# Gated cross-attention block followed by a ternary-weight gated feed-forward block

A Trainium2 kernel in raw Bass, and a series of changes to it. Each change is traced through the code, then its result is given.

The kernel runs a software pipeline over B batch items: every engine walks a list of 32 ticks, `PLAN` (the vector engine a copy with three kinds of step one tick later), whose entries name a step and an item offset, so that projections of one item, attention of the one before and the feed-forward of an earlier one overlap. The tensor engine fills the PSUM buffers `psA`, `psS`, `psO` and `psC`, and the scalar and vector engines empty them, splitting values into high and low 16-bit halves for the next matmuls. The gpsimd engine does SBUF subtractions and normalisation helpers, and the sync engine issues the DMAs. Semaphores counted per item (`a_filled`, `a_free`, `p_done`, `o_filled`, `c_free_v` and others) order each buffer's writer and readers, and `before` computes which earlier use must be released before a PSUM bank is written again. In the first iterations the steps of `W_STEPS`, which load, scale and round the feed-forward weights to ternary values, are interleaved with the pipeline.

## The inputs

The reference program's inputs, by name, type and shape:

~~~text
x: float32 [32, 128, 512]
ctx_2048: float32 [32, 128, 512]
g_xattn: float32 [1]
g_ffn: float32 [1]
L0_xattn_Wq: float32 [512, 128]
L0_xattn_Wkv: float32 [1024, 128]
L0_xattn_Wout: float32 [128, 512]
L0_xattn_bout: float32 [128]
L0_ffn_w_gate: float32 [2048, 512]
L0_ffn_w_up: float32 [2048, 512]
L0_ffn_w_down: float32 [512, 2048]
~~~

## The kernel

This version passes the check below. Parts that the changes do not touch are left out, as marked.

~~~python
import concourse.bass as bass
from concourse import mybir
from contextlib import ExitStack
F32 = mybir.dt.float32
F16 = mybir.dt.float16
BF16 = mybir.dt.bfloat16
F8 = mybir.dt.float8e4
ALU = mybir.AluOpType
ACT = mybir.ActivationFunctionType
AX = mybir.AxisListType
def gated_cross_attention_and_bitlinear_ffn(
    nc, x, ctx, g_xattn, g_ffn, WqT, WkvT, WoutT, bout, w_gateT, w_upT, w_downT, hadamard, eye, y
):
    B, C, N = x.shape
    HID = WqT.shape[1]
    D = 64
    H = HID // D
    NP = H // 2
    NT = N // 128
    FF = w_gateT.shape[1]
    FC = FF // 128
    FS = FF // 512
    LN_EPS = 1e-5
    Q_EPS = 1e-5
    MAGIC = 1536.0
    EXP_SHIFT = 8.0
    cm = ExitStack()
    with cm:
        def sb(name, shape, dt):
            return cm.enter_context(nc.sbuf_tensor(name, shape, dt))
        def pb(name, shape, dt):
            return cm.enter_context(nc.psum_tensor(name, shape, dt))
        def sem(name):
            return cm.enter_context(nc.semaphore(name))
# ... lines 35 to 73 left out
        P = sb("P", [128, 2, 2 * N], F32)
        P_hl = sb("P_hl", [128, 2, 2, NT, N], F16)
        rsum = sb("rsum", [128, NT], F32)
        O = sb("O", [128, NT, HID], F32)
        OT = sb("OT", [128, 2, NP, N], F16)
# ... lines 79 to 85 left out
        xq = sb("xq", [128, N], F16)
        xqT = sb("xqT", [128, NT, 128], BF16)
        cs = sb("cs", [128, 8 + FS], F32)
        th = sb("th", [128, 2, 512], F32)
        hb = sb("hb", [128, 2, FF], F32)
        hT = sb("hT", [128, 2, FF], F16)
        hq = hb[:, 0, 0:FF // 2].bitcast(F16)
        hqT = hT[:, 0, :].bitcast(BF16).rearrange("p (a t) -> p a t", a=FC)
        yo = z[:, 1, :]
        A_BANKS, S_BANKS = 3, 1
        psA = pb("psA", [128, A_BANKS, 512], F32)
        psS = pb("psS", [128, S_BANKS, 512], F32)
        psO = pb("psO", [128, 2, 512], F32)
        psC = pb("psC", [128, 2, 512], F32)
        consts_in, attn_w_in = sem("consts_in"), sem("attn_w_in")
        had_copied = sem("had_copied")
        attn_w_split = sem("attn_w_split")
        raw_in = [sem("raw_in_0"), sem("raw_in_1"), sem("raw_in_2")]
        raw_summed, raw_rounded, abs_done = sem("raw_summed"), sem("raw_rounded"), sem("abs_done")
        w_chain = sem("w_chain")
        w_rowsum, w_sum = sem("w_rowsum"), sem("w_sum")
# ... lines 107 to 137 left out
        A_ORDER = [("q", 0), ("k", 0)]
# ... lines 139 to 145 left out
        A_USES = len(A_ORDER)
        S_USES = H * NT
        HALF = H * NT // 2
        O_ORDER = []
# ... lines 150 to 154 left out
        O_USES = len(O_ORDER)
        C_ORDER = [("zT", 0), ("had", 0), ("xqT", 0)]
# ... lines 157 to 162 left out
        C_USES = len(C_ORDER)
        SCALAR_FREES = ("had", "had2")
        C_FREES_A = sum(name in SCALAR_FREES for name, _ in C_ORDER)
        C_FREES_V = C_USES - C_FREES_A - 1
        A_CHAIN, C_CHAIN = 2, 13
        FLY = 4
        def at(eng, s, per, n, k):
            v = n * per + k
            if isinstance(v, int):
                if v > 0:
                    eng.wait_ge(s, v)
                return
            eng.wait_ge(s, v)
        def before(u, uses, banks=2):
            return (0, u - banks) if u >= banks else (-1, max(v for v in range(uses) if v % banks == u % banks))
        def o_use(name, i):
            return O_ORDER.index((name, i))
        def c_use(name, i):
            return C_ORDER.index((name, i))
        def c_free_count(u):
            if u == C_USES - 1:
                return y_done, 1, 1
            mine = C_ORDER[u][0] in SCALAR_FREES
            count = sum((name in SCALAR_FREES) == mine for name, _ in C_ORDER[:u + 1])
            return (c_free_a, C_FREES_A, count) if mine else (c_free_v, C_FREES_V, count)
        def a_use(name, i):
            return A_ORDER.index((name, i))
        LAST_PROJECTION = max(u for u, (name, _) in enumerate(A_ORDER) if name in "qkv")
        def max_head(i):
            return 2 * (i // (2 * NT)) + i % 2
        def max_tile(i):
            return i // 2 % NT
        LOADS = [(m, piece) for m in range(3) for piece in (0, 1, 2, 3, 0)]
        W_STEPS = [("w_load", 0), ("w_load", 1), ("w_load", 2)]
# ... lines 197 to 203 left out
        TICKS = H * NT
        PV_LAG = 6
        PLAN = [[] for _ in range(TICKS)]
        for k in range(TICKS):
            PLAN[k].append((0, "b_s", (k // NT, k % NT)))
            j = (k - PV_LAG) % TICKS
            offset = 0 if k >= PV_LAG else -1
            PLAN[k].append((offset, "b_pv", (j // NT, j % NT)))
            if j % NT == NT - 1 and j // NT % 2 == 0 and j // NT:
                PLAN[k].append((offset, "b_oT", j // NT // 2 - 1))
        PLAN[PV_LAG - 1].append((-1, "b_oT", NP - 1))
        PLAN[PV_LAG].insert(1, (-1, "b_out", 0))
        PLAN[PV_LAG + 1].append((0, "b_xb", 0))
        PLAN[0].append((0, "a_heads", 1))
        PLAN[1].append((0, "a_maxrow", 1))
        PLAN[PV_LAG + 3].append((2, "a_load", 0))
        for i, (name, j) in enumerate(A_ORDER[:-1]):
            step = {"max": "a_max", "row": "a_maxrow"}.get(name, "a_proj")
            PLAN[2 + i * (TICKS - 2) // (A_USES - 1)].append((1, step, (name, j) if step == "a_proj" else j))
        PLAN[17].append((1, "a_heads", 0))
        PLAN[30].append((2, "a_norm", 0))
        C_START = PV_LAG + 1
        for k, name, i in ([(0, "c_norm", 0), (3, "c_zT", 0), (4, "c_had", 0), (6, "c_xqT", 0)]
                           + [(7 + s, "c_gu", s) for s in range(FS)]
                           + [(11, "c_fly", 0), (12, "c_fly", 1), (14, "c_fly", 2), (15, "c_fly", 3)]
                           + [(17, "c_hT", 0), (18, "c_hT", 1), (19, "c_had2", 0), (19, "c_hT", 2),
                              (20, "c_had2", 1), (20, "c_hT", 3), (21, "c_had2", 2), (22, "c_had2", 3), (23, "c_hq", 0)]
                           + [(26 + q // 2, "c_hqT", q) for q in range(FS)] + [(29, "c_down", 0)]):
            k += C_START
            PLAN[k % TICKS].insert(len(PLAN[k % TICKS]), (-1 - k // TICKS, name, i))
        def delayed(names):
            plan = [[x for x in tick if x[1] not in names] for tick in PLAN]
            for k, tick in enumerate(PLAN):
                late = [x for x in tick if x[1] in names]
                if k + 1 == TICKS:
                    late = [(offset - 1, name, i) for offset, name, i in late]
                plan[(k + 1) % TICKS][0:0] = late
            return plan
        def run(eng, steps_of, plan=PLAN):
            def iteration(t, parity, check):
                for k, tick in enumerate(plan):
                    for offset, name, i in tick:
                        if name in steps_of and (not check or 0 <= t + offset < B):
                            steps_of[name](t + offset, (parity + offset) % 2, i)
                    if check and t in (-1, 0):
                        part = (t + 1) * TICKS + k
                        for name, i in W_STEPS[part * len(W_STEPS) // (2 * TICKS):(part + 1) * len(W_STEPS) // (2 * TICKS)]:
                            if name in steps_of:
                                steps_of[name](i)
            for t in range(-2, 4):
                iteration(t, t % 2, True)
            with eng.Fori(4, B - 3, 2) as t:
                iteration(t, 0, False)
                iteration(t + 1, 1, False)
            for t in range(B - 2, B + 2):
                iteration(t, t % 2, True)
        def butterfly(s):
            w = 128 << s
            a = hb[:, s % 2, :].rearrange("p (g two w) -> p g two w", two=2, w=w)
            o = hb[:, 1 - s % 2, :].rearrange("p (g two w) -> p g two w", two=2, w=w)
            return a, o
        def butterfly_waits(eng, n, s):
            if s == 0:
                at(eng, c_free_v, C_FREES_V, n, c_free_count(c_use("up", FS - 1))[2])
                at(eng, hq_done, 1, n, 0)
            else:
                at(eng, fly_v, FLY, n, s)
                at(eng, fly_p, FLY, n, s)
        def projected(u):
            return sum(name in "qkv" for name, _ in A_ORDER[:u + 1])
        def halves_of(tile, par):
            name, i = tile
            if name == "v":
                return v_hi[:, par, i, :, 0:D], v_lo[:, par, i, :, :]
            part = 0 if name == "q" else 2
            return qk[:, part, i, :], qk[:, part + 1, i, :]
        def shaped_as(dst, bank):
            return bank if len(dst.shape) == 2 else bank.rearrange("p (h d) -> p h d", h=H)
        block = cm.enter_context(nc.Block())
        attn_raw = P[:, :, :].rearrange("p a b -> p (a b)")
        raw = [hb[:, 0, :], hb[:, 1, :], hT[:, :, :].rearrange("p a f -> p (a f)").bitcast(F32)]
        raw_abs = z[:, :, :].rearrange("p a n -> p (a n)").bitcast(F16)
        w_below = th[:, :, :].rearrange("p a f -> p (a f)").bitcast(BF16)
        TERNARY = [(w_gateT, wg_t), (w_upT, wu_t), (w_downT, wd_t)]
        def piece_of(w, m, piece):
            kk = FF // TERNARY[m][1].shape[2]
            return w[:, piece * kk:(piece + 1) * kk, :]
        @block.sync
        def _(sp):
            for dst, src in ((eye32[:], eye), (th[:, 0, 0:128], hadamard),
                             (gates[:, 0:1], g_xattn.unsqueeze(0).to_broadcast([128, 1])),
                             (gates[:, 1:2], g_ffn.unsqueeze(0).to_broadcast([128, 1])),
                             (bo[:, 0:1], bout.unsqueeze(1))):
                sp.dma_start(dst, src).then_inc(consts_in, 16)
            sp.dma_start(attn_raw[:, 0:HID], WqT).then_inc(attn_w_in, 16)
            sp.dma_start(attn_raw[:, HID:3 * HID], WkvT).then_inc(attn_w_in, 16)
            sp.dma_start(attn_raw[:, 3 * HID:3 * HID + NP * C].rearrange("p (a c) -> p a c", a=NP),
                         WoutT.rearrange("(a p) c -> p a c", p=128)).then_inc(attn_w_in, 16)
            def w_load(i):
                m, piece = LOADS[i]
                w, t = TERNARY[m]
                if i >= 3:
                    before_m, j = divmod(i - 3, 5)
                    if j == 0:
                        sp.wait_ge(raw_summed, before_m + 1)
                    else:
                        sp.wait_ge(raw_rounded, 4 * before_m + j)
                sp.dma_start(raw[i % 3].rearrange("p (a f) -> p a f", f=t.shape[2]),
                             piece_of(w.rearrange("(a p) f -> p a f", p=128), m, piece)).then_inc(raw_in[i % 3], 16)
            def a_load(n, par, _):
                at(sp, xb_done, 1, n, -1)
                sp.dma_start(xt[:, par, :], x[n]).then_inc(x_in, 16)
                at(sp, a_lo, 2, n, 0)
                sp.dma_start(ct[:], ctx[n]).then_inc(ctx_in, 16)
            def a_heads(n, par, g):
                at(sp, a_free, A_USES, n, a_use("k", 2 * g + 1) + 1)
                sp.sem_inc(passed, 1)
                at(sp, s_filled, S_USES, n, (g + 1) * HALF - S_USES)
                pairs = slice(g * NP // 2, (g + 1) * NP // 2)
                for odd in range(2):
                    heads = slice(4 * g + odd, 4 * g + odd + 3, 2)
                    own = slice(D * odd, D * odd + D)
                    for part, dst in ((2, k1[0:D, heads, :]), (3, k1[D:2 * D, heads, :]), (0, q1[0:D, heads, :]),
                                      (0, q1[D:2 * D, heads, :]), (2, k2[0:D, heads, :]), (1, q2[0:D, heads, :])):
                        sp.dma_start(dst, qk[own, part, pairs, :]).then_inc(heads_in[g], 16)
            def a_maxrow(n, par, g):
                at(sp, a_free, A_USES, n, a_use("row", g) + 1)
                sp.sem_inc(passed, 1)
                at(sp, s_filled, S_USES, n, (g + 1) * HALF - S_USES)
                sp.dma_start(q2[D:D + 1, 4 * g:4 * g + 4, :], max_row[:, g, :]).then_inc(max_in[g], 16)
            def c_down(n, par, _):
                at(sp, y_done, 1, n, 1)
                sp.dma_start(y[n], yo).then_inc(out_done, 16)
            run(sp, dict(w_load=w_load, a_load=a_load, a_heads=a_heads, a_maxrow=a_maxrow, c_down=c_down))
            sp.wait_ge(out_done, 16 * B)
        @block.gpsimd
        def _(pool):
            G = nc.gpsimd
            G.memset(minus_half[:], -0.5).then_inc(half_done, 1)
            G.memset(ln_eps[:], LN_EPS).then_inc(half_done, 1)
            pool.wait_ge(half_done, 2)
            def a_norm(n, par, _):
                at(pool, a_chain, A_CHAIN, n, 2)
                G.tensor_tensor(a_rs[:, 0:1], a_mv[:, 1:2], ln_eps[:], ALU.add).then_inc(a_var, 1)
                at(pool, a_var, 1, n, 1)
                at(pool, a_hi, 3, n, 0)
                G.tensor_tensor(a_rs[:, 1:2], a_rs[:, 0:1], minus_half[:], ALU.pow).then_inc(a_rstd, 1)
                at(pool, a_filled, A_USES, n, LAST_PROJECTION + 1 - A_USES)
                at(pool, a_hi, 3, n, 2)
                G.tensor_tensor(x_hl[:, 1, :], xn[:], x_hl[:, 0, :], ALU.subtract).then_inc(a_lo, 1)
                at(pool, a_hi, 3, n, 3)
                G.tensor_tensor(c_hl[:, 1, :], ct[:], c_hl[:, 0, :], ALU.subtract).then_inc(a_lo, 1)
            def b_xb(n, par, _):
                at(pool, o_free, O_USES, n, 0)
                at(pool, x_in, 16, n, 16)
                G.tensor_tensor(xb[:], xt[:, par, :], bo[:, 1:2].to_broadcast([128, N]), ALU.add).then_inc(xb_done, 1)
            def c_norm(n, par, _):
                at(pool, c_chain, C_CHAIN, n, 2)
                G.tensor_tensor(c_rs[:, 0:1], c_mv[:, 1:2], ln_eps[:], ALU.add).then_inc(c_var, 1)
                at(pool, c_var, 1, n, 1)
                G.tensor_tensor(c_rs[:, 1:2], c_rs[:, 0:1], minus_half[:], ALU.pow).then_inc(c_rstd, 1)
                at(pool, c_chain, C_CHAIN, n, 3)
                at(pool, out_done, 16, n, 0)
                for stage in range(2):
                    w = 128 << stage
                    a = z[:, stage, :].rearrange("p (g two w) -> p g two w", two=2, w=w)
                    o = z[:, 1 - stage, :].rearrange("p (g two w) -> p g two w", two=2, w=w)
                    if stage:
                        at(pool, z_chain, 4, n, 2)
                    G.tensor_tensor(o[:, :, 0, :], a[:, :, 0, :], a[:, :, 1, :], ALU.add).then_inc(z_chain, 1)
                    G.tensor_tensor(o[:, :, 1, :], a[:, :, 0, :], a[:, :, 1, :], ALU.subtract).then_inc(z_chain, 1)
            def c_fly(n, par, s):
                butterfly_waits(pool, n, s)
                a, o = butterfly(s)
                G.tensor_tensor(o[:, :, 1, :], a[:, :, 0, :], a[:, :, 1, :], ALU.subtract).then_inc(fly_p, 1)
            def b_s(n, par, hj):
                h, jt = hj
                if jt % 2 == 0:
                    return
                c = (h * NT + jt) // 2
                off, last = (0, h - 2) if h >= 2 else (-1, H + h - 2)
                at(pool, o_filled, O_USES, n, off * O_USES + o_use("pv", last) + 1)
                at(pool, p_hi, S_USES // 2, n, c + 1)
                part = slice(jt - 1, jt + 1)
                G.tensor_tensor(P_hl[:, h % 2, 1, part, :], P[:, c % 2, :].rearrange("p (t i) -> p t i", t=2),
                                P_hl[:, h % 2, 0, part, :], ALU.subtract).then_inc(p_lo, 1)
            pool.wait_ge(tb_done, 1)
            run(pool, dict(b_s=b_s, a_norm=a_norm, b_xb=b_xb, c_norm=c_norm, c_fly=c_fly))
        @block.vector
        def _(dve):
            V = nc.vector
            V.memset(ones32[:], 1.0).then_inc(ones_done, 1)
            V.memset(shift[:], EXP_SHIFT).then_inc(ones_done, 1)
            V.memset(magic[:], MAGIC).then_inc(ones_done, 1)
            V.memset(k2[D:D + 1, :, :], 1.0).then_inc(ones_done, 1)
            V.memset(v_hi[:, :, :, :, D:D + 1].rearrange("p a t h o -> p (a t h) o"), 1.0).then_inc(ones_done, 1)
            dve.wait_ge(consts_in, 16 * 5)
# ... lines 401 to 403 left out
            def link(ins):
                links[0] += 1
                ins.then_inc(w_chain, 1)
                dve.wait_ge(w_chain, links[0])
# ... lines 408 to 414 left out
            link(V.tensor_tensor(wqkv_lo[:], w_in, wqkv_hi[:], ALU.subtract))
            V.tensor_tensor(wo_lo, wo_in, wo_hi, ALU.subtract).then_inc(attn_w_split, 1)
            dve.wait_ge(tanh_done, 1)
            V.tensor_tensor(bo[:, 1:2], bo[:, 0:1], tg[:, 0:1], ALU.mult).then_inc(tb_done, 1)
            dve.wait_ge(tb_done, 1)
            dve.wait_ge(had_copied, 1)
            def w_scale(m):
                dve.wait_ge(abs_done, 4 * (m + 1))
                V.tensor_reduce(ws[:, 12:13], w_abs_sum[:], AX.X, ALU.add).then_inc(w_rowsum, 1)
                dve.wait_ge(w_sum, m + 1)
                link(V.tensor_scalar(ws[:, m:m + 1], psC[:, 0, 0:1], 1.0 / (N * FF), Q_EPS, ALU.mult, ALU.max))
                link(V.tensor_scalar(ws[:, 4 + m:5 + m], ws[:, m:m + 1], 0.5, None, ALU.mult))
                link(V.tensor_scalar(ws[:, 8 + m:9 + m], ws[:, m:m + 1], -0.5, None, ALU.mult))
            def w_round(i):
# ... lines 429 to 432 left out
                V.scalar_tensor_tensor(t, raw[i % 3], ws[:, 4 + m:5 + m], w_below, ALU.is_gt,
                                       ALU.subtract, saturate=False).then_inc(raw_rounded, 1)
                dve.wait_ge(raw_rounded, 4 * m + i % 5)
            def w_finish(_):
                link(V.tensor_scalar(ws[:, 4:7], ws[:, 0:3], 1.0 / 127.0, None, ALU.mult))
                V.tensor_tensor(ws[:, 7:8], ws[:, 6:7], tg[:, 1:2], ALU.mult).then_inc(w_ready, 1)
                dve.wait_ge(w_ready, 1)
# ... lines 440 to 448 left out
                at(dve, a_hi, 3, n, 1)
                at(dve, a_filled, A_USES, n, LAST_PROJECTION + 1 - A_USES)
                V.tensor_copy(x_hl[:, 0, :], xn[:]).then_inc(a_hi, 1)
                at(dve, ctx_in, 16, n, 16)
                V.tensor_copy(c_hl[:, 0, :], ct[:]).then_inc(a_hi, 1)
            def a_proj(n, par, tile):
                u = A_ORDER.index(tile)
                at(dve, a_split_hi, 3 * NT, n, projected(u))
                hi, lo = halves_of(tile, par)
                V.tensor_tensor(lo, shaped_as(lo, psA[:, u % A_BANKS, :]), hi, ALU.subtract).then_inc(a_free, 1)
            def a_max(n, par, i):
                h, it, u = max_head(i), max_tile(i), a_use("max", i)
                if i % HALF == 0:
                    at(dve, a_filled, A_USES, n, a_use("row", i // HALF) + 1 - A_USES)
                at(dve, a_filled, A_USES, n, u + 1)
                V.tensor_reduce(neg_max[:, h, it:it + 1], psA[:, u % A_BANKS, :], AX.X, ALU.max,
                                negate=True).then_inc(a_free, 1)
            def a_maxrow(n, par, g):
                u = a_use("row", g)
                at(dve, a_filled, A_USES, n, u + 1)
                at(dve, max_in[g], 16, n, 0)
                V.tensor_copy(max_row[:, g, :], psA[0:4 * NT, u % A_BANKS, 0:64].bitcast(F16)).then_inc(a_free, 1)
            def b_pv(n, par, hi):
                h, it = hi
                if it != NT - 1:
                    return
                u = o_use("pv", h)
                at(dve, o_filled, O_USES, n, u + 1)
                o = psO[:, u % 2, 0:NT * (D + 1)].rearrange("p (t d) -> p t d", t=NT)
                at(dve, o_free, O_USES, n, u)
                V.reciprocal(rsum[:].unsqueeze(2), o[:, :, D:D + 1]).then_inc(o_rsum, 1)
                at(dve, o_rsum, H, n, h + 1)
                if h % 2 == 0:
                    at(dve, o_filled, O_USES, n, o_use("oT", h // 2) + 1 - O_USES)
                V.tensor_tensor(O[:, :, h * D:(h + 1) * D], o[:, :, 0:D],
                                rsum[:].unsqueeze(2).to_broadcast([128, NT, D]), ALU.mult).then_inc(o_free, 1)
            def b_oT(n, par, p):
                at(dve, o_hi, NP, n, p + 1)
                V.tensor_tensor(OT[:, 1, p, :], psO[:, o_use("oT", p) % 2, :], OT[:, 0, p, :],
                                ALU.subtract).then_inc(o_free, 1)
            def b_out(n, par, _):
                at(dve, o_filled, O_USES, n, O_USES)
                at(dve, xb_done, 1, n, 1)
                at(dve, y_done, 1, n, 0)
                V.scalar_tensor_tensor(y1[:], psO[:, (O_USES - 1) % 2, :], tg[:, 0:1], xb[:], ALU.mult,
                                       ALU.add).then_inc(o_free, 1)
            def c_norm(n, par, _):
                at(dve, o_free, O_USES, n, O_USES)
                V.bn_stats(c_stat[:], y1[:]).then_inc(c_chain, 1)
# ... lines 498 to 502 left out
                V.tensor_scalar(z[:, 0, :], y1[:], c_mv[:, 0:1], c_rs[:, 1:2], ALU.subtract,
                                ALU.mult).then_inc(c_chain, 1)
            def c_zT(n, par, _):
                at(dve, c_hi, 1 + FS, n, 1)
                V.tensor_tensor(zT[:, 1, :], psC[:, c_use("zT", 0) % 2, :], zT[:, 0, :],
                                ALU.subtract).then_inc(c_free_v, 1)
            def c_had(n, par, _):
                u = c_use("had", 0)
                at(dve, c_filled, C_USES, n, u + 1)
                V.tensor_reduce(cs[:, 0:1], psC[:, u % 2, :], AX.X, ALU.max,
                                apply_absolute_value=True).then_inc(c_chain, 1)
                at(dve, c_chain, C_CHAIN, n, 4)
                V.tensor_scalar(cs[:, 1:2], cs[:, 0:1], float(N) ** -0.5, Q_EPS, ALU.mult,
                                ALU.max).then_inc(c_chain, 1)
                at(dve, c_chain, C_CHAIN, n, 5)
                V.reciprocal(cs[:, 2:3], cs[:, 1:2]).then_inc(c_chain, 1)
# ... lines 519 to 522 left out
                V.tensor_tensor(cs[:, 6:7], cs[:, 4:5], cs[:, 5:6], ALU.mult).then_inc(xq_scale, 1)
            def c_xqT(n, par, _):
                u = c_use("xqT", 0)
                at(dve, c_filled, C_USES, n, u + 1)
                V.tensor_scalar(xqT[:, :, :].rearrange("p a t -> p (a t)"), psC[:, u % 2, 0:N // 2].bitcast(F16),
                                MAGIC, None, ALU.subtract).then_inc(c_free_v, 1)
            def c_gu(n, par, s):
                g, u = c_use("gate", s), c_use("up", s)
                at(dve, th_done, FS, n, s + 1)
# ... lines 532 to 536 left out
                V.scalar_tensor_tensor(hb[:, 0, 512 * s:512 * s + 512], th[:, 1, :], cs[:, 6:7], psC[:, u % 2, :],
                                       ALU.mult, ALU.mult).then_inc(c_free_v, 1)
            def c_fly(n, par, s):
                butterfly_waits(dve, n, s)
                a, o = butterfly(s)
                V.tensor_tensor(o[:, :, 0, :], a[:, :, 0, :], a[:, :, 1, :], ALU.add).then_inc(fly_v, 1)
            def c_hT(n, par, q):
                at(dve, c_hi, 1 + FS, n, 2 + q)
                fl = slice(512 * q, 512 * q + 512)
                V.tensor_tensor(hT[:, 1, fl], psC[:, c_use("hT", q) % 2, :], hT[:, 0, fl],
                                ALU.subtract).then_inc(c_free_v, 1)
            def c_had2(n, par, q):
                at(dve, c_free_a, C_FREES_A, n, c_free_count(c_use("had2", q))[2])
                V.tensor_reduce(cs[:, 8 + q:9 + q], hb[:, 1, 512 * q:512 * q + 512], AX.X, ALU.max,
                                apply_absolute_value=True).then_inc(f2_max, 1)
            def c_hq(n, par, _):
                at(dve, f2_max, FS, n, FS)
                V.tensor_reduce(cs[:, 0:1], cs[:, 8:8 + FS], AX.X, ALU.max).then_inc(c_chain, 1)
                at(dve, c_chain, C_CHAIN, n, 9)
                V.tensor_scalar(cs[:, 1:2], cs[:, 0:1], 128.0 ** -0.5, Q_EPS, ALU.mult, ALU.max).then_inc(c_chain, 1)
                at(dve, c_chain, C_CHAIN, n, 10)
                V.reciprocal(cs[:, 2:3], cs[:, 1:2]).then_inc(c_chain, 1)
# ... lines 559 to 563 left out
                V.tensor_scalar(hq, hb[:, 1, :], cs[:, 3:4], MAGIC, ALU.mult, ALU.add).then_inc(hq_done, 1)
            def c_hqT(n, par, q):
                u = c_use("hqT", q)
                at(dve, c_filled, C_USES, n, u + 1)
                V.tensor_scalar(hqT[:, 4 * q:4 * q + 4, :].rearrange("p a t -> p (a t)"),
                                psC[:, u % 2, 0:256].bitcast(F16), MAGIC, None, ALU.subtract).then_inc(c_free_v, 1)
            def c_down(n, par, _):
                at(dve, c_filled, C_USES, n, C_USES)
                at(dve, out_done, 16, n, 0)
                V.scalar_tensor_tensor(yo, psC[:, (C_USES - 1) % 2, :], cs[:, 7:8], y1[:], ALU.mult,
                                       ALU.add).then_inc(y_done, 1)
            run(dve, dict(w_scale=w_scale, w_round=w_round, w_ready=w_finish, a_norm=a_norm, a_proj=a_proj, a_max=a_max, a_maxrow=a_maxrow, b_pv=b_pv, b_oT=b_oT,
                          b_out=b_out, c_norm=c_norm, c_zT=c_zT, c_had=c_had, c_xqT=c_xqT, c_gu=c_gu, c_fly=c_fly,
                          c_hT=c_hT, c_had2=c_had2, c_hq=c_hq, c_hqT=c_hqT, c_down=c_down),
                plan=delayed(("a_proj", "a_max", "a_maxrow")))
        @block.scalar
        def _(act):
            S = nc.scalar
            act.wait_ge(consts_in, 16 * 5)
            S.activation(tg[:], gates[:], ACT.Tanh).then_inc(tanh_done, 1)
            act.wait_ge(ones_done, 6)
            def w_abs(i):
                m, piece = LOADS[i]
                act.wait_ge(raw_in[i % 3], 16 * (i // 3 + 1))
                if piece == 0:
                    act.wait_ge(had_copied, 1)
                    if m:
                        act.wait_ge(w_rowsum, m)
                S.activation(raw_abs[:], raw[i % 3], ACT.Abs, accum_out=w_abs_sum[:, piece:piece + 1]).then_inc(abs_done, 1)
                act.wait_ge(abs_done, 4 * m + piece + 1)
                if piece == 0:
                    S.copy(w_seen[:], w_abs_sum[:, 0:1]).then_inc(raw_summed, 1)
            def a_proj(n, par, tile):
                u = A_ORDER.index(tile)
                at(act, a_filled, A_USES, n, u + 1)
                name, i = tile
                if name == "q":
                    if i % 2 == 0:
                        at(act, heads_in[i // 2], 16 * 12, n, 0)
                elif name == "v" and i == 0:
                    at(act, o_filled, O_USES, n, o_use("pv", H - 1) + 1 - 2 * O_USES)
                hi, _ = halves_of(tile, par)
                S.copy(hi, shaped_as(hi, psA[:, u % A_BANKS, :])).then_inc(a_split_hi, 1)
            def b_s(n, par, hj):
                h, jt = hj
                u = h * NT + jt
                c = u // 2
                at(act, s_filled, S_USES, n, u + 1)
                if jt % 2 == 0:
                    at(act, p_lo, S_USES // 2, n, c - 1)
                S.activation(P[:, c % 2, (jt % 2) * N:(jt % 2 + 1) * N], psS[:, u % S_BANKS, :], ACT.Exp,
                             bias=shift[:]).then_inc(p_done, 1)
                if jt % 2:
                    off, last = (0, h - 2) if h >= 2 else (-1, H + h - 2)
                    at(act, o_filled, O_USES, n, off * O_USES + o_use("pv", last) + 1)
                    at(act, p_done, S_USES, n, u + 1)
                    S.copy(P_hl[:, h % 2, 0, jt - 1:jt + 1, :],
                           P[:, c % 2, :].rearrange("p (t i) -> p t i", t=2)).then_inc(p_hi, 1)
            def b_oT(n, par, p):
                u = o_use("oT", p)
                at(act, o_filled, O_USES, n, u + 1)
                at(act, o_filled, O_USES, n, 0)
                S.copy(OT[:, 0, p, :], psO[:, u % 2, :]).then_inc(o_hi, 1)
            def c_zT(n, par, _):
                at(act, c_filled, C_USES, n, c_use("zT", 0) + 1)
                S.copy(zT[:, 0, :], psC[:, c_use("zT", 0) % 2, :]).then_inc(c_hi, 1)
            def c_had(n, par, _):
                at(act, xq_scale, 2, n, 1)
                S.activation(xq[:], psC[:, c_use("had", 0) % 2, :], ACT.Identity, bias=magic[:],
                             scale=cs[:, 3:4]).then_inc(c_free_a, 1)
            def c_gu(n, par, s):
                g = c_use("gate", s)
                at(act, c_filled, C_USES, n, g + 1)
                at(act, c_free_v, C_FREES_V, n, c_free_count(g)[2] - 1)
                S.activation(th[:, 0, :], psC[:, g % 2, :], ACT.Tanh, scale=cs[:, 4:5]).then_inc(th_done, 1)
            def c_hT(n, par, q):
                u = c_use("hT", q)
                at(act, c_filled, C_USES, n, u + 1)
                S.copy(hT[:, 0, 512 * q:512 * q + 512], psC[:, u % 2, :]).then_inc(c_hi, 1)
            def c_had2(n, par, q):
                u = c_use("had2", q)
                at(act, c_filled, C_USES, n, u + 1)
                S.copy(hb[:, 1, 512 * q:512 * q + 512], psC[:, u % 2, :]).then_inc(c_free_a, 1)
            act.wait_ge(attn_w_split, 1)
            run(act, dict(w_abs=w_abs, a_proj=a_proj, b_s=b_s, b_oT=b_oT, c_zT=c_zT, c_had=c_had, c_gu=c_gu, c_hT=c_hT,
                          c_had2=c_had2))
        @block.tensor
        def _(pe):
            mm = nc.tensor.matmul
            def split(out, a_hi, a_lo, b_hi, b_lo, first=True, last=True):
                mm(out, a_hi, b_hi, start=first, stop=False)
                mm(out, a_lo, b_hi, start=False, stop=False)
                return mm(out, a_hi, b_lo, start=False, stop=last)
            pe.wait_ge(ones_done, 6)
            pe.wait_ge(attn_w_split, 1)
            def w_scale(m):
                pe.wait_ge(w_rowsum, m + 1)
                mm(psC[:, 0, 0:1], ones32[:], ws[:, 12:13], start=True, stop=True).then_inc(w_sum, 1)
            def w_finish(_):
                pe.wait_ge(w_ready, 1)
            def a_bank(n, use):
                off, u = before(use, A_USES, A_BANKS)
                at(pe, a_free, A_USES, n, off * A_USES + u + 1)
                return psA[:, use % A_BANKS, :]
            def a_proj(n, par, tile):
                use = A_ORDER.index(tile)
                out = a_bank(n, use)
                if use == 0:
                    at(pe, a_hi, 3, n, 3)
                    at(pe, a_lo, 2, n, 2)
                name, i = tile
                cols = slice(128 * i, 128 * i + 128)
                if name == "v":
                    v = slice(2 * HID, 3 * HID)
                    last = split(out, c_hl[:, 0, cols], c_hl[:, 1, cols], wqkv_hi[:, v], wqkv_lo[:, v])
                else:
                    w = slice(cols.start + HID * (name == "k"), cols.stop + HID * (name == "k"))
                    of = x_hl if name == "q" else c_hl
                    last = split(out, wqkv_hi[:, w], wqkv_lo[:, w], of[:, 0, :], of[:, 1, :])
                last.then_inc(a_filled, 1)
            def a_max(n, par, i):
                h, it, use = max_head(i), max_tile(i), a_use("max", i)
                out = a_bank(n, use)
                if i % (2 * NT) == 0:
                    at(pe, a_split_hi, 3 * NT, n, projected(a_use("k", h // 2)))
                rows = slice(D * (h % 2), D * (h % 2) + D)
                mm(out, qk[rows, 0, h // 2, 128 * it:128 * it + 128], qk[rows, 2, h // 2, :],
                   start=True, stop=True).then_inc(a_filled, 1)
            def a_maxrow(n, par, g):
                use = a_use("row", g)
                a_bank(n, use)
                at(pe, a_free, A_USES, n, a_use("max", (g + 1) * HALF - 1) + 1)
                nc.tensor.transpose(psA[0:4 * NT, use % A_BANKS, 0:64].bitcast(F16),
                                    neg_max[:, 4 * g:4 * g + 4, :].rearrange("p h t -> p (h t)"),
                                    eye16[:]).then_inc(a_filled, 1)
            def b_s(n, par, hj):
                h, jt = hj
                use = h * NT + jt
                if jt == 0 and h % 4 == 0:
                    at(pe, heads_in[h // 4], 16 * 12, n, 16 * 12)
                    at(pe, max_in[h // 4], 16, n, 16)
                off, u = before(use, S_USES, S_BANKS)
                at(pe, p_done, S_USES, n, off * S_USES + u + 1)
                keys = slice(128 * jt, 128 * jt + 128)
                mm(psS[:, use % S_BANKS, :], k1[:, h, keys], q1[:, h, :], start=True, stop=False)
                mm(psS[:, use % S_BANKS, :], k2[:, h, keys], q2[:, h, :], start=False, stop=True).then_inc(s_filled, 1)
            def b_pv(n, par, hi):
                h, it = hi
                use = o_use("pv", h)
                if it == 0:
                    off, u = before(use, O_USES)
                    at(pe, o_free, O_USES, n, off * O_USES + u + 1)
                    at(pe, p_lo, S_USES // 2, n, (h + 1) * NT // 2)
                    at(pe, a_free, A_USES, n, a_use("v", NT - 1) + 1)
                out = psO[:, use % 2, it * (D + 1):(it + 1) * (D + 1)]
                for jt in range(NT):
                    hi, lo = (P_hl[:, h % 2, half, jt, 128 * it:128 * it + 128] for half in range(2))
                    mm(out, hi, v_hi[:, par, jt, h, :], start=jt == 0, stop=False)
                    mm(out[:, 0:D], hi, v_lo[:, par, jt, h, :], start=False, stop=False)
                    last = mm(out, lo, v_hi[:, par, jt, h, :], start=False, stop=jt == NT - 1)
                if it == NT - 1:
                    last.then_inc(o_filled, 1)
# ... lines 726 to 740 left out
            def c_bank(n, name, i):
                use = c_use(name, i)
                off, u = before(use, C_USES)
                s, per, count = c_free_count(u)
                at(pe, s, per, n, off * per + count)
                return psC[:, use % 2, :]
            def c_zT(n, par, _):
                out = c_bank(n, "zT", 0)
                at(pe, z_chain, 4, n, 4)
                for b in range(NT):
                    last = nc.tensor.transpose(out[:, 128 * b:128 * b + 128], z[:, 0, 128 * b:128 * b + 128], eye32[:])
                last.then_inc(c_filled, 1)
            def hadamard128(out, t, col):
                mm(out, t[:, 0, col:col + 128], had16[:], start=True, stop=False)
                return mm(out, t[:, 1, col:col + 128], had16[:], start=False, stop=True)
            def c_had(n, par, _):
                out = c_bank(n, "had", 0)
                at(pe, c_free_v, C_FREES_V, n, 1)
                for b in range(NT):
                    last = hadamard128(out[:, 128 * b:128 * b + 128], zT, 128 * b)
                last.then_inc(c_filled, 1)
            def c_xqT(n, par, _):
                out = c_bank(n, "xqT", 0)
                at(pe, c_free_a, C_FREES_A, n, 1)
                for b in range(NT):
                    last = nc.tensor.transpose(out[:, 64 * b:64 * b + 64].bitcast(F16), xq[:, 128 * b:128 * b + 128],
                                               eye16[:])
                last.then_inc(c_filled, 1)
            def c_gu(n, par, s):
                if s == 0:
                    at(pe, c_free_v, C_FREES_V, n, c_free_count(c_use("xqT", 0))[2])
                for name, w in (("gate", wg_t), ("up", wu_t)):
                    out = c_bank(n, name, s)
                    pe.sem_inc(pe_passed, 1)
                    for b in range(NT):
                        last = mm(out, xqT[:, b, :], w[:, b, 512 * s:512 * s + 512], start=b == 0, stop=b == NT - 1)
                    last.then_inc(c_filled, 1)
            def c_hT(n, par, q):
                out = c_bank(n, "hT", q)
                if q == 0:
                    at(pe, fly_v, FLY, n, FLY)
                    at(pe, fly_p, FLY, n, FLY)
                for b in range(4):
                    last = nc.tensor.transpose(out[:, 128 * b:128 * b + 128],
                                               hb[:, 0, 512 * q + 128 * b:512 * q + 128 * b + 128], eye32[:])
                last.then_inc(c_filled, 1)
            def c_had2(n, par, q):
                out = c_bank(n, "had2", q)
                at(pe, c_free_v, C_FREES_V, n, c_free_count(c_use("hT", q))[2])
                for b in range(4):
                    last = hadamard128(out[:, 128 * b:128 * b + 128], hT, 512 * q + 128 * b)
                last.then_inc(c_filled, 1)
            def c_hqT(n, par, q):
                out = c_bank(n, "hqT", q)
                at(pe, hq_done, 1, n, 1)
                for b in range(4):
                    last = nc.tensor.transpose(out[:, 64 * b:64 * b + 64].bitcast(F16),
                                               hq[:, 512 * q + 128 * b:512 * q + 128 * b + 128], eye16[:])
                last.then_inc(c_filled, 1)
            def c_down(n, par, _):
                out = c_bank(n, "down", 0)
                at(pe, c_free_v, C_FREES_V, n, c_free_count(c_use("hqT", FS - 1))[2])
                pe.sem_inc(pe_passed, 1)
                for c in range(FC):
                    last = mm(out, hqT[:, c, :], wd_t[:, c, :], start=c == 0, stop=c == FC - 1)
                last.then_inc(c_filled, 1)
            run(pe, dict(w_scale=w_scale, w_ready=w_finish, a_proj=a_proj, a_max=a_max, a_maxrow=a_maxrow, b_s=b_s, b_pv=b_pv, b_oT=b_oT, b_out=b_out,
                         c_zT=c_zT, c_had=c_had, c_xqT=c_xqT, c_gu=c_gu, c_hT=c_hT, c_had2=c_had2, c_hqT=c_hqT,
                         c_down=c_down))
def kernel(x, ctx_2048, g_xattn, g_ffn, L0_xattn_Wq, L0_xattn_Wkv, L0_xattn_Wout, L0_xattn_bout,
           L0_ffn_w_gate, L0_ffn_w_up, L0_ffn_w_down):
    import numpy as np
# ... lines 813 to 825 left out
    args = {k: nc.dram_tensor("in_" + k, v.shape, mybir.dt.from_np(v.dtype), kind="ExternalInput").ap()
            for k, v in arrays.items()}
    y = nc.dram_tensor("out_y", x.shape, F32, kind="ExternalOutput").ap()
# ... lines 829 to 832 left out
~~~

## The check

Each version is built for the chip and then run in the instruction-level simulator with its race detector on. The run must end, and the outputs must be finite and agree with the reference within bounds. A version can fail by a data race (a PSUM bank conflict among them), a semaphore race, a deadlock, NaN or inf, wrong values, a read of memory that it has not written, or a refusal by the build. The simulator fills memory that was never written with NaN and refuses most reads of bytes that still belong to an earlier tile.

## Change 1, to the kernel above

~~~diff
--- before.py
+++ after.py
@@ -662,9 +662,9 @@
             def w_finish(_):
                 pe.wait_ge(w_ready, 1)
             def a_bank(n, use):
-                off, u = before(use, A_USES, A_BANKS)
+                off, u = before(use, A_USES)
                 at(pe, a_free, A_USES, n, off * A_USES + u + 1)
-                return psA[:, use % A_BANKS, :]
+                return psA[:, use % 2, :]
             def a_proj(n, par, tile):
                 use = A_ORDER.index(tile)
                 out = a_bank(n, use)
~~~

The change makes `a_bank` on the tensor engine use two banks of `psA`, for both its wait on `a_free` and the slice it returns, while the other uses of `psA` keep `A_BANKS`. Two things are to be checked: whether `a_proj` and `a_max` write the bank that their readers take at `u % A_BANKS`, and whether the `a_free` wait covers the last reader of each bank written.

`A_ORDER` opens with `q` 0 and `k` 0, uses 0 and 1, for which `% 2` and `% 3` name the same bank. Use 2 is written through `a_bank` into bank 2 % 2 = 0. It cannot be a row, since `a_maxrow` waits for 16 `max` uses to be freed. Its reader, `S.copy(hi, shaped_as(hi, psA[:, u % A_BANKS, :]))` or the `V.tensor_reduce` of `a_max`, waits for `a_filled` to reach 3 and takes bank 2 % 3 = 2. `a_bank` now gives only banks 0 and 1, and the transpose in `a_maxrow`, on 16 partitions and 64 words, comes later than this, so nothing has written bank 2. Use 2 therefore reads 128 partitions by 512 words that were never filled.

The `a_free` wait fails as well. Use 4 is written to bank 0 once `a_free` reaches 3, which releases use 2, while use 3 reads bank 3 % 3 = 0 and is not counted. That write needs the third increment, which comes from the vector engine's read for use 2, so the unwritten bank is met first.

Verdict: it reads memory that it has not written, or goes out of bounds.

Result: the version read memory that it had not written, or went out of bounds.

~~~text
RuntimeError: Attempt to read data for psum tensor psA (id: 1) accessed memory that's uninitialized
~~~

## Change 2, to the kernel above

~~~diff
--- before.py
+++ after.py
@@ -92,9 +92,8 @@
         hq = hb[:, 0, 0:FF // 2].bitcast(F16)
         hqT = hT[:, 0, :].bitcast(BF16).rearrange("p (a t) -> p a t", a=FC)
         yo = z[:, 1, :]
-        A_BANKS, S_BANKS = 3, 1
-        psA = pb("psA", [128, A_BANKS, 512], F32)
-        psS = pb("psS", [128, S_BANKS, 512], F32)
+        psA = pb("psA", [128, 2, 512], F32)
+        psS = pb("psS", [128, 2, 512], F32)
         psO = pb("psO", [128, 2, 512], F32)
         psC = pb("psC", [128, 2, 512], F32)
         consts_in, attn_w_in = sem("consts_in"), sem("attn_w_in")
@@ -173,8 +172,8 @@
                     eng.wait_ge(s, v)
                 return
             eng.wait_ge(s, v)
-        def before(u, uses, banks=2):
-            return (0, u - banks) if u >= banks else (-1, max(v for v in range(uses) if v % banks == u % banks))
+        def before(u, uses):
+            return (0, u - 2) if u >= 2 else (-1, max(v for v in range(uses) if v % 2 == u % 2))
         def o_use(name, i):
             return O_ORDER.index((name, i))
         def c_use(name, i):
@@ -455,19 +454,19 @@
                 u = A_ORDER.index(tile)
                 at(dve, a_split_hi, 3 * NT, n, projected(u))
                 hi, lo = halves_of(tile, par)
-                V.tensor_tensor(lo, shaped_as(lo, psA[:, u % A_BANKS, :]), hi, ALU.subtract).then_inc(a_free, 1)
+                V.tensor_tensor(lo, shaped_as(lo, psA[:, u % 2, :]), hi, ALU.subtract).then_inc(a_free, 1)
             def a_max(n, par, i):
                 h, it, u = max_head(i), max_tile(i), a_use("max", i)
                 if i % HALF == 0:
                     at(dve, a_filled, A_USES, n, a_use("row", i // HALF) + 1 - A_USES)
                 at(dve, a_filled, A_USES, n, u + 1)
-                V.tensor_reduce(neg_max[:, h, it:it + 1], psA[:, u % A_BANKS, :], AX.X, ALU.max,
+                V.tensor_reduce(neg_max[:, h, it:it + 1], psA[:, u % 2, :], AX.X, ALU.max,
                                 negate=True).then_inc(a_free, 1)
             def a_maxrow(n, par, g):
                 u = a_use("row", g)
                 at(dve, a_filled, A_USES, n, u + 1)
                 at(dve, max_in[g], 16, n, 0)
-                V.tensor_copy(max_row[:, g, :], psA[0:4 * NT, u % A_BANKS, 0:64].bitcast(F16)).then_inc(a_free, 1)
+                V.tensor_copy(max_row[:, g, :], psA[0:4 * NT, u % 2, 0:64].bitcast(F16)).then_inc(a_free, 1)
             def b_pv(n, par, hi):
                 h, it = hi
                 if it != NT - 1:
@@ -574,8 +573,7 @@
                                        ALU.add).then_inc(y_done, 1)
             run(dve, dict(w_scale=w_scale, w_round=w_round, w_ready=w_finish, a_norm=a_norm, a_proj=a_proj, a_max=a_max, a_maxrow=a_maxrow, b_pv=b_pv, b_oT=b_oT,
                           b_out=b_out, c_norm=c_norm, c_zT=c_zT, c_had=c_had, c_xqT=c_xqT, c_gu=c_gu, c_fly=c_fly,
-                          c_hT=c_hT, c_had2=c_had2, c_hq=c_hq, c_hqT=c_hqT, c_down=c_down),
-                plan=delayed(("a_proj", "a_max", "a_maxrow")))
+                          c_hT=c_hT, c_had2=c_had2, c_hq=c_hq, c_hqT=c_hqT, c_down=c_down))
         @block.scalar
         def _(act):
             S = nc.scalar
@@ -603,7 +601,7 @@
                 elif name == "v" and i == 0:
                     at(act, o_filled, O_USES, n, o_use("pv", H - 1) + 1 - 2 * O_USES)
                 hi, _ = halves_of(tile, par)
-                S.copy(hi, shaped_as(hi, psA[:, u % A_BANKS, :])).then_inc(a_split_hi, 1)
+                S.copy(hi, shaped_as(hi, psA[:, u % 2, :])).then_inc(a_split_hi, 1)
             def b_s(n, par, hj):
                 h, jt = hj
                 u = h * NT + jt
@@ -611,7 +609,7 @@
                 at(act, s_filled, S_USES, n, u + 1)
                 if jt % 2 == 0:
                     at(act, p_lo, S_USES // 2, n, c - 1)
-                S.activation(P[:, c % 2, (jt % 2) * N:(jt % 2 + 1) * N], psS[:, u % S_BANKS, :], ACT.Exp,
+                S.activation(P[:, c % 2, (jt % 2) * N:(jt % 2 + 1) * N], psS[:, u % 2, :], ACT.Exp,
                              bias=shift[:]).then_inc(p_done, 1)
                 if jt % 2:
                     off, last = (0, h - 2) if h >= 2 else (-1, H + h - 2)
@@ -662,9 +660,9 @@
             def w_finish(_):
                 pe.wait_ge(w_ready, 1)
             def a_bank(n, use):
-                off, u = before(use, A_USES, A_BANKS)
+                off, u = before(use, A_USES)
                 at(pe, a_free, A_USES, n, off * A_USES + u + 1)
-                return psA[:, use % A_BANKS, :]
+                return psA[:, use % 2, :]
             def a_proj(n, par, tile):
                 use = A_ORDER.index(tile)
                 out = a_bank(n, use)
@@ -693,7 +691,7 @@
                 use = a_use("row", g)
                 a_bank(n, use)
                 at(pe, a_free, A_USES, n, a_use("max", (g + 1) * HALF - 1) + 1)
-                nc.tensor.transpose(psA[0:4 * NT, use % A_BANKS, 0:64].bitcast(F16),
+                nc.tensor.transpose(psA[0:4 * NT, use % 2, 0:64].bitcast(F16),
                                     neg_max[:, 4 * g:4 * g + 4, :].rearrange("p h t -> p (h t)"),
                                     eye16[:]).then_inc(a_filled, 1)
             def b_s(n, par, hj):
@@ -702,11 +700,11 @@
                 if jt == 0 and h % 4 == 0:
                     at(pe, heads_in[h // 4], 16 * 12, n, 16 * 12)
                     at(pe, max_in[h // 4], 16, n, 16)
-                off, u = before(use, S_USES, S_BANKS)
+                off, u = before(use, S_USES)
                 at(pe, p_done, S_USES, n, off * S_USES + u + 1)
                 keys = slice(128 * jt, 128 * jt + 128)
-                mm(psS[:, use % S_BANKS, :], k1[:, h, keys], q1[:, h, :], start=True, stop=False)
-                mm(psS[:, use % S_BANKS, :], k2[:, h, keys], q2[:, h, :], start=False, stop=True).then_inc(s_filled, 1)
+                mm(psS[:, use % 2, :], k1[:, h, keys], q1[:, h, :], start=True, stop=False)
+                mm(psS[:, use % 2, :], k2[:, h, keys], q2[:, h, :], start=False, stop=True).then_inc(s_filled, 1)
             def b_pv(n, par, hi):
                 h, it = hi
                 use = o_use("pv", h)
~~~

The change gives `psA` and `psS` two banks each instead of three and one, fixes `before` at two banks, and runs the vector engine on `PLAN` without `delayed`. Two things are to be checked: whether the `a_free` and `p_done` counts from `before` cover the last read of each reused bank, and whether the vector engine's waits in `PLAN` order can all be met by the other engines.

Four PSUM buffers of two banks fill the eight banks. The waits count 12 projections, 32 `max` and 2 `row` uses per item, so `A_USES` is 46. `a_bank` waits for `a_free` at 46n + u − 1, raised by use u − 2, or for u below 2 by uses 44 and 45 of the item before. The vector queue is strict FIFO, so that count covers the use. A projection is also read by the scalar copy, but the subtract that raises `a_free` first waits for `a_split_hi`. `psS` has one reader, the exponential, and `p_done` must reach 32n + u − 1, its use u − 2.

All engines now walk one list. A vector A step waits for `a_filled` or `a_split_hi` of its own entry; the tensor engine's part waits for `a_free` of an earlier entry, and `b_s` for the exponential two ticks back. The scalar copy and the gpsimd subtract in `b_s` look ahead within a tick, to `o_filled` of a `b_pv` with `it` 3, which itself holds no wait. Each chain ends at earlier entries.

Verdict: it passes the check.

Result: the version passed the check.

## Change 3, on top of change 2

~~~diff
--- before.py
+++ after.py
@@ -212,35 +212,27 @@
                 PLAN[k].append((offset, "b_oT", j // NT // 2 - 1))
         PLAN[PV_LAG - 1].append((-1, "b_oT", NP - 1))
         PLAN[PV_LAG].insert(1, (-1, "b_out", 0))
-        PLAN[PV_LAG + 1].append((0, "b_xb", 0))
+        PLAN[4].append((0, "b_xb", 0))
         PLAN[0].append((0, "a_heads", 1))
         PLAN[1].append((0, "a_maxrow", 1))
-        PLAN[PV_LAG + 3].append((2, "a_load", 0))
+        PLAN[8].append((2, "a_load", 0))
         for i, (name, j) in enumerate(A_ORDER[:-1]):
             step = {"max": "a_max", "row": "a_maxrow"}.get(name, "a_proj")
             PLAN[2 + i * (TICKS - 2) // (A_USES - 1)].append((1, step, (name, j) if step == "a_proj" else j))
         PLAN[17].append((1, "a_heads", 0))
         PLAN[30].append((2, "a_norm", 0))
-        C_START = PV_LAG + 1
-        for k, name, i in ([(0, "c_norm", 0), (3, "c_zT", 0), (4, "c_had", 0), (6, "c_xqT", 0)]
-                           + [(7 + s, "c_gu", s) for s in range(FS)]
-                           + [(11, "c_fly", 0), (12, "c_fly", 1), (14, "c_fly", 2), (15, "c_fly", 3)]
-                           + [(17, "c_hT", 0), (18, "c_hT", 1), (19, "c_had2", 0), (19, "c_hT", 2),
-                              (20, "c_had2", 1), (20, "c_hT", 3), (21, "c_had2", 2), (22, "c_had2", 3), (23, "c_hq", 0)]
-                           + [(26 + q // 2, "c_hqT", q) for q in range(FS)] + [(29, "c_down", 0)]):
+        C_START = PV_LAG + 2
+        for k, name, i in ([(0, "c_norm", 0), (2, "c_zT", 0), (3, "c_had", 0), (5, "c_xqT", 0)]
+                           + [(6 + s, "c_gu", s) for s in range(FS)]
+                           + [(10 + s, "c_fly", s) for s in range(FLY)]
+                           + [(15, "c_hT", 0), (16, "c_hT", 1), (17, "c_had2", 0), (18, "c_hT", 2),
+                              (19, "c_had2", 1), (20, "c_hT", 3), (21, "c_had2", 2), (22, "c_had2", 3), (23, "c_hq", 0)]
+                           + [(25 + q, "c_hqT", q) for q in range(FS)] + [(29, "c_down", 0)]):
             k += C_START
             PLAN[k % TICKS].insert(len(PLAN[k % TICKS]), (-1 - k // TICKS, name, i))
-        def delayed(names):
-            plan = [[x for x in tick if x[1] not in names] for tick in PLAN]
-            for k, tick in enumerate(PLAN):
-                late = [x for x in tick if x[1] in names]
-                if k + 1 == TICKS:
-                    late = [(offset - 1, name, i) for offset, name, i in late]
-                plan[(k + 1) % TICKS][0:0] = late
-            return plan
-        def run(eng, steps_of, plan=PLAN):
+        def run(eng, steps_of):
             def iteration(t, parity, check):
-                for k, tick in enumerate(plan):
+                for k, tick in enumerate(PLAN):
                     for offset, name, i in tick:
                         if name in steps_of and (not check or 0 <= t + offset < B):
                             steps_of[name](t + offset, (parity + offset) % 2, i)
@@ -769,7 +761,6 @@
                     at(pe, c_free_v, C_FREES_V, n, c_free_count(c_use("xqT", 0))[2])
                 for name, w in (("gate", wg_t), ("up", wu_t)):
                     out = c_bank(n, name, s)
-                    pe.sem_inc(pe_passed, 1)
                     for b in range(NT):
                         last = mm(out, xqT[:, b, :], w[:, b, 512 * s:512 * s + 512], start=b == 0, stop=b == NT - 1)
                     last.then_inc(c_filled, 1)
@@ -798,7 +789,6 @@
             def c_down(n, par, _):
                 out = c_bank(n, "down", 0)
                 at(pe, c_free_v, C_FREES_V, n, c_free_count(c_use("hqT", FS - 1))[2])
-                pe.sem_inc(pe_passed, 1)
                 for c in range(FC):
                     last = mm(out, hqT[:, c, :], wd_t[:, c, :], start=c == 0, stop=c == FC - 1)
                 last.then_inc(c_filled, 1)
~~~

The change moves `b_xb`, `a_load` and several of the `c_` steps to other ticks of `PLAN`, drops the unused `delayed`, and removes the increments of `pe_passed`. Two things are to be checked: whether `b_xb` at `PLAN[4]` can have its `o_free` wait met without work queued behind it, and whether the steps that use `psC` are still issued in the order that `C_ORDER` numbers them.

`b_xb` of item n waits for `o_free` at n × `O_USES`, raised last by `b_out` of item n − 1 at `PLAN[6]`, two ticks on. That `b_out` needs `xb_done` at n, from the iteration before, and `y_done` at n − 1, from `c_down` at 29 + 8 = 37, tick 5. It also needs the tensor engine to reach tick 6. There the scores wait for the exponential of use 4, and scalar steps through tick 6 need `p_lo` no higher than 16n + 2, raised by gpsimd at ticks 1 and 3. Nothing that gpsimd holds behind tick 4 is required.

`C_ORDER` is not edited. The old and new lists both issue `zT`, `had`, `xqT`, the `gu` steps, `hT` 0 and 1, then `had2` and `hT` alternately up to `hT` 3, then `had2` 2 and 3, then `hqT` and `down`. An item's steps span k = 8 to 37, ending at tick 5, before the next item's `c_zT` at tick 10, so use numbers rise on every engine.

Verdict: it passes the check.

Result: the version passed the check.

## Change 4, on top of change 3

~~~diff
--- before.py
+++ after.py
@@ -273,7 +273,7 @@
         block = cm.enter_context(nc.Block())
         attn_raw = P[:, :, :].rearrange("p a b -> p (a b)")
         raw = [hb[:, 0, :], hb[:, 1, :], hT[:, :, :].rearrange("p a f -> p (a f)").bitcast(F32)]
-        raw_abs = z[:, :, :].rearrange("p a n -> p (a n)").bitcast(F16)
+        raw_abs = P_hl[:, 0, 0, :, :].rearrange("p t i -> p (t i)")
         w_below = th[:, :, :].rearrange("p a f -> p (a f)").bitcast(BF16)
         TERNARY = [(w_gateT, wg_t), (w_upT, wu_t), (w_downT, wd_t)]
         def piece_of(w, m, piece):
@@ -761,6 +761,7 @@
                     at(pe, c_free_v, C_FREES_V, n, c_free_count(c_use("xqT", 0))[2])
                 for name, w in (("gate", wg_t), ("up", wu_t)):
                     out = c_bank(n, name, s)
+                    pe.sem_inc(pe_passed, 1)
                     for b in range(NT):
                         last = mm(out, xqT[:, b, :], w[:, b, 512 * s:512 * s + 512], start=b == 0, stop=b == NT - 1)
                     last.then_inc(c_filled, 1)
@@ -789,6 +790,7 @@
             def c_down(n, par, _):
                 out = c_bank(n, "down", 0)
                 at(pe, c_free_v, C_FREES_V, n, c_free_count(c_use("hqT", FS - 1))[2])
+                pe.sem_inc(pe_passed, 1)
                 for c in range(FC):
                     last = mm(out, hqT[:, c, :], wd_t[:, c, :], start=c == 0, stop=c == FC - 1)
                 last.then_inc(c_filled, 1)
~~~

The change places `raw_abs`, the output of `w_abs`, in `P_hl[:, 0, 0]` instead of `z`, and adds increments of `pe_passed` in `c_gu` and `c_down`. Two things are to be checked: whether every `w_abs` write to `P_hl` is ordered against the `b_s` writes and the `b_s` and `b_pv` reads of those bytes, and whether no wait depends on the value of `pe_passed`.

`raw_abs` is now the 2048 high halves of an even head. `iteration` deals `W_STEPS` over 64 parts, the last 32 in t = 0, when item 0 runs `b_s` and `b_pv`. The third matrix's first `w_abs`, `LOADS[10]`, depends on 11 loads, 8 `w_abs`, 2 `w_scale` and 6 `w_round` steps: 27 of 43, while t = −1 holds 21. It falls in t = 0.

There the scalar engine copies head 2 into these bytes at ticks 9 and 11, and `b_pv` reads them at ticks 14 to 17. The scalar engine learns that they are read only at tick 17, when `b_s` of head 4 waits for `o_filled` and refills them. Even heads follow one another so, and from tick 1 one is always live. `w_abs` waits for `raw_in`, `had_copied`, `w_rowsum` and `abs_done`, which carry weights and constants and not the end of that `b_pv`. Its write to `P_hl` is unordered against the tensor engine's reads. It also destroys softmax weights, but the race stands at the store itself. The `pe_passed` increments hold nothing back.

Verdict: it fails with a data race.

Result: the version failed with a data race.

~~~text
RaceCondition: Single-core race (core 0)
WRITE(P_hl) without proper synchronization with prior op READ(P_hl) which is PE instruction #248, but this WRITE is only synchronized with PE instructions through #246.
Prior Instruction I-6446 :  PE Matmult out=[dt.float32@psO_set+65:[[1024, 128], [1, 64]]] in=[dt.float16@v_lo_set+128:[[4096, 128], [1, 64]], dt.float16@P_hl_set+128:[[8192, 128], [1, 128]]] start_tensor_calc=False stop_tensor_calc=False tile_size=(128, 128) tile_position=(0, 0) 
Current Instruction I-4193 : ACT Activation wait:S[w_rowsum]>=2 out=[dt.float16@P_hl_set:[[8192, 128], [1, 2048]], dt.float32@w_abs_sum_set:[[4, 128], [1, 1]]] in=[dt.float32@hb_set+2048:[[4096, 128], [1, 2048]], 0, 1, 0] func=ActivationFunctionType.Abs  update:S[abs_done]++1
~~~

## Change 5, to the kernel above

~~~diff
--- before.py
+++ after.py
@@ -461,7 +461,7 @@
                 if i % HALF == 0:
                     at(dve, a_filled, A_USES, n, a_use("row", i // HALF) + 1 - A_USES)
                 at(dve, a_filled, A_USES, n, u + 1)
-                V.tensor_reduce(neg_max[:, h, it:it + 1], psA[:, u % A_BANKS, :], AX.X, ALU.max,
+                V.tensor_reduce(neg_max[:, h, it:it + 1], psA[:, u % 2, :], AX.X, ALU.max,
                                 negate=True).then_inc(a_free, 1)
             def a_maxrow(n, par, g):
                 u = a_use("row", g)
~~~

The change makes `a_max` on the vector engine read `psA` at bank `u % 2` instead of `u % A_BANKS`. Two things are to be checked: whether the bank that `V.tensor_reduce` reads is the one that the tensor engine's `a_max` filled for use `u`, and whether the `a_filled` and `a_free` waits keep that read apart from the tensor engine's writes to the same bank.

The tensor engine's `a_max` fills bank u % 3, through `psA[:, use % A_BANKS, :]`. The reduce reads bank u % 2, which agrees only for u % 6 of 0 or 1. The waits count 12 projections, 32 `max` and 2 `row` uses, 46 in all. Remainders 2 and 4 make the reduce read bank 0. They cover 15 indices, and with `q` 0 and `k` 0 at indices 0 and 1 only 12 others are not `max`, so some `max` reads bank 0 in place of its own bank.

For remainder 2, bank 0 belongs to use u + 1. The reduce waits for `a_filled` at u + 1, which says nothing of that use, and, unless that use is a row, the tensor engine writes it once `a_free` reaches u − 1, before this reduce has counted. For remainder 4 the writer is use u + 2, let in at `a_free` u, again without this reduce. The Trainium skill, page "PSUM — Partial Sum Buffer", forbids two engines on one bank and quadrant at once. The reduce also takes another tile's maximum, but values are compared only at the end.

Verdict: it fails with a data race.

Result: the version failed with a data race.

~~~text
PsumBankConflict: PSUM bank conflict (core 0): DVE READ(psA) and the earlier PE WRITE(psA) both use PSUM bank 0, partitions 0-31, and nothing orders them: the earlier instruction is PE instruction #8 and engine DVE is only synchronized with PE instructions through #7. Two engines may not access one 2048-byte PSUM bank within the same 32-partition quadrant at the same time, reads included and whether or not their bytes overlap (here partitions 0-127 on PE and 0-127 on DVE): the bank is one single-ported RAM per partition and the hardware does not arbitrate. On trn2 the NEFF runs to completion and NRT reports TRAINIUM_NC_ERROR_TYPE_PSUM_COLLISION (NRT_EXEC_COMPLETED_WITH_ERR, code 1004), a colliding read can return corrupted data and a colliding Activation or DVE write is mostly dropped; measured for every pairing of a PE write, an Activation read or write and a DVE read or write in one block, clean across quadrants and across banks. Order the two with a semaphore wait, or put them on different banks. (neuron-cc's scheduler fences such pairs, in a pass concourse does not run; Tile serializes the accesses to each PSUM bank.)
[cut]
~~~
